# A change to a kernel

A Trainium2 kernel in raw Bass for eight cores. Each change is traced through the code before it is run; then its result is given, and at the end why.

## The inputs

From the reference program:

~~~python
kernel_name = 'mk_seq_postln_d1_jaxref_4096_3df94e'
def setup_inputs(seed: int = 0):
    np.random.seed(seed)
    _w = jnp.asarray
    def _L0_attn_setup():
        import jax, jax.numpy as jnp
        import numpy as np
        import math
        NUM_HEADS = 32
        HEAD_DIM = 128
        HIDDEN = NUM_HEADS * HEAD_DIM
        BATCH = 2
        SEQ = 2048
        def _alibi_slopes(n_heads):
            closest_pow2 = 2 ** math.floor(math.log2(n_heads))
            base = 2.0 ** (-2.0 ** (-(math.log2(closest_pow2) - 3)))
            slopes = [base ** i for i in range(1, closest_pow2 + 1)]
            if closest_pow2 != n_heads:
                extra_base = 2.0 ** (-2.0 ** (-(math.log2(2 * closest_pow2) - 3)))
                n_extra = min(closest_pow2, n_heads - closest_pow2)
                slopes += [extra_base ** i for i in range(1, 2 * n_extra + 1, 2)]
            return jnp.asarray(slopes, dtype=jnp.float32)
        key = jax.random.key(seed)
        k1, k2, k3, k4 = jax.random.split(key, 4)
        hidden_states = jax.random.normal(k1, (BATCH, SEQ, HIDDEN), dtype=jnp.float32)
        Wq = jax.random.normal(k2, (HIDDEN, HIDDEN), dtype=jnp.float32) * 0.02
        Wkv = jax.random.normal(k3, (HIDDEN, 2 * HEAD_DIM), dtype=jnp.float32) * 0.02
        Wo = jax.random.normal(k4, (HIDDEN, HIDDEN), dtype=jnp.float32) * 0.02
        return {'hidden_states': hidden_states, 'Wq': Wq, 'Wkv': Wkv, 'Wo': Wo}
    _L0_attn_in = _L0_attn_setup()
    def _L0_ffn_setup():
        import jax, jax.numpy as jnp
        import numpy as np
        H = 4096
        I = 11008
        B, S = (2, 2048)
        key = jax.random.key(seed)
        k1, k2, k3 = jax.random.split(key, 3)
        x = jax.random.normal(k1, (B, S, H), dtype=jnp.float32)
        w_gate_up = jax.random.normal(k2, (2 * I, H), dtype=jnp.float32) * 0.02
        w_down = jax.random.normal(k3, (H, I), dtype=jnp.float32) * 0.02
        return {'x': x, 'w_gate_up': w_gate_up, 'w_down': w_down}
    _L0_ffn_in = _L0_ffn_setup()
    _d = {
        "L0_attn_hidden_states": _L0_attn_in["hidden_states"],
        "L0_attn_Wq": _L0_attn_in["Wq"],
        "L0_attn_Wkv": _L0_attn_in["Wkv"],
        "L0_attn_Wo": _L0_attn_in["Wo"],
        "L0_ffn_w_gate_up": _L0_ffn_in["w_gate_up"],
        "L0_ffn_w_down": _L0_ffn_in["w_down"],
    }
    _x0 = _d["L0_attn_hidden_states"]
    _d["L0_attn_hidden_states"] = jax.random.normal(jax.random.fold_in(jax.random.key(seed), 1), (4, 2048, 4096), dtype=_x0.dtype)
    del _x0
    return _d
~~~

## The kernel

This version passes the check below. Parts that the changes do not touch are left out, as marked.

~~~python
import math
import numpy as np
import ml_dtypes
import concourse.bass as bass
import concourse.mybir as mybir
from concourse.bass_utils import run_bass_kernel_spmd
F32 = mybir.dt.float32
BF16 = mybir.dt.bfloat16
AF = mybir.ActivationFunctionType
ALU = mybir.AluOpType
B, S, H, NH, HD = 4, 2048, 4096, 32, 128
IC = H // 128
NT = S // 128
II = 11008
NJ = II // 128
EPS = 1e-5
SCALE = HD ** -0.5
NEG = -1.0e30
NCORES = 8
NTOK = 1024
NHC = 8
NBO = 8
NBD = (NJ + 3) // 4
NRES = 30
def _alibi_slopes(n_heads):
    closest_pow2 = 2 ** math.floor(math.log2(n_heads))
    base = 2.0 ** (-(2.0 ** (-(math.log2(closest_pow2) - 3))))
    slopes = [base ** i for i in range(1, closest_pow2 + 1)]
    if closest_pow2 != n_heads:
        extra_base = 2.0 ** (-(2.0 ** (-(math.log2(2 * closest_pow2) - 3))))
        n_extra = min(closest_pow2, n_heads - closest_pow2)
        slopes += [extra_base ** i for i in range(1, 2 * n_extra + 1, 2)]
    return slopes
PERM = [15 - s // 2 if s % 2 == 0 else s // 2 for s in range(NT)]
SLOPES32 = np.asarray(_alibi_slopes(NH), dtype=np.float32)
CONST_VALS = [SCALE, -1.0, 1.0, 0.0, EPS, -0.5]
_NC_CACHE = [None]
def build_program():
    nc = bass.Bass("TRN2", target_bir_lowering=False)
    XO = nc.dram_tensor("XO", [128, IC, NTOK], F32, kind="ExternalInput").ap()
    XZ = nc.dram_tensor("XZ", [2, 128, IC, 512], F32, kind="ExternalInput").ap()
    QW = nc.dram_tensor("QW", [NH, 128, IC, 128], F32, kind="ExternalInput").ap()
    KVW = nc.dram_tensor("KVW", [128, IC, 256], F32, kind="ExternalInput").ap()
    XON = nc.dram_tensor("XON", [8, 128, H], F32, kind="ExternalInput").ap()
    OW = nc.dram_tensor("OW", [NHC, 128, NH, 512], F32, kind="ExternalInput").ap()
    GATE = nc.dram_tensor("GATE", [NJ, 128, IC, 128], F32, kind="ExternalInput").ap()
    UPW = nc.dram_tensor("UPW", [NJ, 128, IC, 128], F32, kind="ExternalInput").ap()
    DWT = nc.dram_tensor("DWT", [NHC, 128, NJ, 512], F32, kind="ExternalInput").ap()
    BPAIR = nc.dram_tensor("BPAIR", [16, 128, S], F32, kind="ExternalInput").ap()
    IDENT = nc.dram_tensor("IDENT", [128, 128], BF16, kind="ExternalInput").ap()
    CONSTS = nc.dram_tensor("CONSTS", [128, len(CONST_VALS)], F32,
                            kind="ExternalInput").ap()
    xa_sp = nc.dram_tensor("xa_sp", [8, 128, H], F32, kind="Internal").ap()
    y_sp = nc.dram_tensor("y_sp", [8, 128, H], F32, kind="Internal").ap()
    h_sp = nc.dram_tensor("h_sp", [NJ, 128, NTOK], BF16, kind="Internal").ap()
    attn_sp = nc.dram_tensor("attn_sp", [NH // 2, 128, S], BF16,
                             kind="Internal").ap()
    OUT = nc.dram_tensor("OUT", [8, 128, H], F32, kind="ExternalOutput").ap()
    ident = nc.alloc_sbuf_tensor("ident", [128, 128], BF16)
    consts = nc.alloc_sbuf_tensor("consts", [128, len(CONST_VALS)], F32)
    for ci, cv in enumerate(CONST_VALS):
        nc.const_aps.register(F32, cv, consts[:, ci:ci + 1])
    def sems(name, n):
        return [nc.alloc_semaphore("s_%s%d" % (name, i)) for i in range(n)]
    s_w0, s_xp, s_qw, s_xz = sems("w0", 4), sems("xp", 16), sems("qw", 3), sems("xz", 8)
    s_bp, s_asp = sems("bp", 2), sems("asp", 2)
    s_qmm, s_qe = nc.alloc_semaphore("s_qmm"), nc.alloc_semaphore("s_qe")
    s_cst, s_kvo = nc.alloc_semaphore("s_cst"), nc.alloc_semaphore("s_kvo")
    s_kv, s_kve = nc.alloc_semaphore("s_kv"), nc.alloc_semaphore("s_kve")
    s_vt, s_vte = nc.alloc_semaphore("s_vt"), nc.alloc_semaphore("s_vte")
    s_ska, s_skb = nc.alloc_semaphore("s_ska"), nc.alloc_semaphore("s_skb")
    s_qk, s_exp = nc.alloc_semaphore("s_qk"), nc.alloc_semaphore("s_exp")
    s_ri = nc.alloc_semaphore("s_ri")
    s_tl, s_tle = nc.alloc_semaphore("s_tl"), nc.alloc_semaphore("s_tle")
    s_th, s_the = nc.alloc_semaphore("s_th"), nc.alloc_semaphore("s_the")
    s_at, s_ot = nc.alloc_semaphore("s_at"), nc.alloc_semaphore("s_ot")
    s_pv, s_ae = nc.alloc_semaphore("s_pv"), nc.alloc_semaphore("s_ae")
    s_atl, s_ow, s_xl = sems("atl", 7), sems("ow", 8), sems("xl", 4)
    s_x67, s_xr = nc.alloc_semaphore("s_x67"), nc.alloc_semaphore("s_xr")
    s_oa = nc.alloc_semaphore("s_oa")
    s_bb = nc.alloc_semaphore("s_bb")
    s_xaA, s_xaB = nc.alloc_semaphore("s_xaA"), nc.alloc_semaphore("s_xaB")
    s_spA, s_spB = nc.alloc_semaphore("s_spA"), nc.alloc_semaphore("s_spB")
    s_sp67, s_ln = nc.alloc_semaphore("s_sp67"), nc.alloc_semaphore("s_ln")
    s_gu, s_hs = sems("gu", 3), sems("hs", 2)
    s_xt, s_xca = nc.alloc_semaphore("s_xt"), nc.alloc_semaphore("s_xca")
    s_xcd = nc.alloc_semaphore("s_xcd")
    s_ff, s_si = nc.alloc_semaphore("s_ff"), nc.alloc_semaphore("s_si")
    s_hd = nc.alloc_semaphore("s_hd")
    s_hr, s_wd, s_yr = sems("hr", 7), sems("wd", 4), sems("yr", 8)
    s_ys, s_yl = sems("ys", 8), sems("yl", 8)
    s_db, s_ya = nc.alloc_semaphore("s_db"), nc.alloc_semaphore("s_ya")
    s_y = nc.alloc_semaphore("s_y")
    s_va, s_rs = nc.alloc_semaphore("s_va"), nc.alloc_semaphore("s_rs")
    s_bs = nc.alloc_semaphore("s_bs")
    s_mv, s_out = nc.alloc_semaphore("s_mv"), nc.alloc_semaphore("s_out")
    s_f1, s_f2 = nc.alloc_semaphore("s_f1"), nc.alloc_semaphore("s_f2")
    NPRE = 5
    QB = 3
    QS = 4
    NFIL = (NH - NPRE) * 2 * IC
    NUN = 256
    def fill_to(u):
        if u >= 228:
            return NFIL
        goal = int(round(NFIL / 228.0 * u))
        if u % 16 >= 12:
            goal = max(goal, (2 * (u // 16 + 2) - NPRE) * 2 * IC)
        return min(goal, NFIL)
    q_lo, q_hi = [0] * NUN, [0] * NUN
    pos = 0
    for u in range(NUN):
        q_lo[u] = pos
        pos = max(pos, min(fill_to(u + 1), (pos // IC + 1) * IC))
        q_hi[u] = pos
    q_done = [range(q_lo[u] // IC, q_hi[u] // IC) for u in range(NUN)]
    width = [128 * (PERM[u % 16] + 1) for u in range(NUN)]
    wide = [w > 1024 for w in width]
    hi_half = [False] * NUN
    n_wide = [0] * NUN
    ska_lo, ska_hi, skb_hi = [0] * NUN, [0] * NUN, [0] * NUN
    a_ska = b_ska = b_skb = cnt = 0
    a_unit = b_unit = -1
    for u in range(NUN):
        if wide[u]:
            cnt += 1
# ... lines 127 to 129 left out
        elif a_unit <= b_unit:
            ska_lo[u] = a_ska
            a_ska, a_unit = u + 1, u
        else:
            hi_half[u] = True
            ska_hi[u], skb_hi[u] = b_ska, b_skb
            b_ska, b_skb, b_unit = u + 1, 0, u
        n_wide[u] = cnt
    qw_cnt = [(i - 2) // QB + 1 for i in range(NH)]
    AB = 64 * 1024
    A0 = 16896
    def at(name, shape, dt, off):
        return nc.alloc_sbuf_tensor_at(name, shape, dt, offset=A0 + off)
# ... lines 143 to 148 left out
    QP = at("QP", [128, QS, NT, 128], BF16, 28672 + AB + QB * 8192)
    Z0 = 28672 + AB + QB * 8192 + QS * 4096
    xz0 = at("xz0", [128, IC, 512], BF16, Z0)
    xz1 = at("xz1", [128, IC, 512], BF16, Z0 + 32768)
    bp = at("bp", [128, 2, S], F32, Z0)
    attnP = at("attnP", [128, 2, 16, 128], BF16, Z0 + 16384)
    ptr = at("ptr", [128, 4, S], BF16, 12288)
    sbs = at("sbs", [128, 3, S], F32, Z0 + 32768)
# ... lines 157 to 185 left out
    YOFF = [0, 114688, 16384, 32768, 49152, 65536, 135168, 151552]
    YJ = [7, 21, 31, 39, 47, 55, 69, 77]
# ... lines 188 to 193 left out
    def yx(i):
        return yxa[:, i] if i < 6 else yxb[:, i - 6]
    def hview(j):
        if j < 14:
            return hres0[:, j]
        if j < 24:
            return hres1[:, j - 14]
        if j < 30:
            return hres2[:, j - 24]
        if j < 62:
            return hres3[:, j - 30]
        return hres4[:, j - 62]
    def xa_chunk(i, hc):
        if i < 4:
            return xaA[:, i, 512 * hc:512 * hc + 512]
        if i == 4:
            return xa4[:, 512 * hc:512 * hc + 512]
        if i == 5 and hc < 6:
            return xa5a[:, 512 * hc:512 * hc + 512]
        if i == 5:
            return xa5b[:, 512 * hc - 3072:512 * hc - 2560]
        return st67[:, i - 6]
    JOBS = ([(0, 0, 1), (1, 0, 1), (2, 0, 1), (0, 1, 2), (1, 1, 2), (2, 1, 2)]
            + [(j, 0, 2) for j in range(3, NJ)])
    NJOB = len(JOBS)
    def job_banks(k):
        if k < 6:
            b = (2 * k) % 8
            return b, b + 1
        b = 4 * (JOBS[k][0] % 2)
        return b, b + 2
    def job_free(k):
        if k < 4:
            return 0
        if k < 6:
            return k - 3
        return (4, 6)[k - 6] if k < 8 else k - 1
    xz = [xz0, xz1]
    pbuf = [pb01[:, 0], pb01[:, 1], pb23[:, 0], pb23[:, 1]]
    attnV = attnT.ap().rearrange("p z h s (r two) -> p z h (s r) two", two=2)
    Kf = Ksb.ap().rearrange("p t r -> p (t r)")
    with (
        nc.psum_tensor("ps", [128, 8 * 512], F32) as ps,
        nc.Block() as blk,
    ):
        def bank(b, n=1):
            return ps[:, b * 512:(b + n) * 512]
        vtp = ps[:, 0:2 * 512].bitcast(BF16)
        tpl = ps[:, 4 * 512:5 * 512].bitcast(BF16)
        tph = ps[:, 5 * 512:6 * 512].bitcast(BF16)
        at_b = bank(6)
        def attn_dst(g):
            c = g % 4
            if g < 56:
                return attnP[:, g // 4 % 2, 4 * c:4 * c + 4, :]
            return attnT[:, c // 2, g // 4, 4 * (c % 2):4 * (c % 2) + 4, :]
        def xt_bank(c):
            b = c % 4 if c < 16 else 6 + c % 2
            return ps[:, 512 * b:512 * b + 512].bitcast(BF16)
        def xt_dst(c):
            i, q = c // 4, c % 4
            return x2T[:, i // 4, 8 * q:8 * q + 8,
                       128 * (i % 4):128 * (i % 4) + 128]
        def qhead_evac(e, src, qh):
            i, half = qh // 2, qh % 2
            p = i // 2
            dst = QP[:, p % QS, 8 * half:8 * half + 8, :].rearrange(
                "p s (r two) -> p s r two", two=2)[:, :, :, i % 2]
            return dst, src.rearrange("p (s r) -> p s r", r=64)
        @blk.gpsimd
        def _(e):
            for g in range(4):
                c = slice(8 * g, 8 * g + 8)
                e.dma_start(kvw[:, c, :], KVW[:, c, :]).then_inc(s_w0[g], 16)
                e.dma_start(qwb[:, 0, c, :], QW[0][:, c, :]).then_inc(s_w0[g], 16)
                e.dma_start(qwb[:, 1, c, :], QW[1][:, c, :]).then_inc(s_w0[g], 16)
                for i in range(4 * g, 4 * g + 4):
                    e.dma_start(xown[:, 2 * i:2 * i + 2, :],
                                XO[:, 2 * i:2 * i + 2, :]).then_inc(s_xp[i], 16)
            e.dma_start(qwb[:, 2], QW[2]).then_inc(s_qw[2], 16)
            e.wait_ge(s_qmm, 2)
            e.dma_start(qwb[:, 0], QW[3]).then_inc(s_qw[0], 16)
            for g in range(4):
                c = slice(8 * g, 8 * g + 8)
                e.dma_start(xz0[:, c, :], XZ[0][:, c, :]).then_inc(s_xz[g], 16)
            e.wait_ge(s_qmm, 4)
            e.dma_start(qwb[:, 1], QW[4]).then_inc(s_qw[1], 16)
            for g in range(4):
                c = slice(8 * g, 8 * g + 8)
                e.dma_start(xz1[:, c, :], XZ[1][:, c, :]).then_inc(s_xz[4 + g], 16)
            for i in range(5, NH):
                e.wait_ge(s_qmm, 2 * (i - 3) + 2)
                e.dma_start(qwb[:, i % QB], QW[i]).then_inc(s_qw[i % QB], 16)
            e.wait_ge(s_qmm, 2 * NH)
            e.wait_ge(s_qk, 16 * 14)
            for n in range(NHC * NBO):
                if n >= NBO:
                    e.wait_ge(s_bb, n - NBO + 1)
                e.dma_start(owb[:, n % NBO],
                            OW[n // NBO][:, 4 * (n % NBO):4 * (n % NBO) + 4, :]
                            ).then_inc(s_ow[n % NBO], 16)
            e.wait_ge(s_spA, 16 * NHC)
            for j in range(NJ):
                if j < 3:
                    e.wait_ge(s_ln, 2 * (j + 1))
                else:
                    e.wait_ge(s_ff, j + 1)
                e.dma_start(gub[:, j % 3, 0], GATE[j]).then_inc(s_gu[j % 3], 16)
                e.dma_start(gub[:, j % 3, 1], UPW[j]).then_inc(s_gu[j % 3], 16)
            for g in range(NHC * NBD):
                hc, k = g // NBD, g % NBD
                j0, j1 = 4 * k, min(NJ, 4 * k + 4)
                if g >= 4:
                    e.wait_ge(s_db, g - 3)
                e.dma_start(wdb[:, g % 4, 0:j1 - j0, :],
                            DWT[hc][:, j0:j1, :]).then_inc(s_wd[g % 4], 16)
        @blk.sync
        def _(e):
            e.dma_start(ident[:], IDENT).then_inc(s_cst, 16)
            e.dma_start(consts[:], CONSTS).then_inc(s_cst, 16)
            e.wait_ge(s_kv, 1)
            e.dma_start(bp[:, 0], BPAIR[0]).then_inc(s_bp[0], 16)
            e.dma_start(bp[:, 1], BPAIR[1]).then_inc(s_bp[1], 16)
            for p in range(16):
                if p < 14:
                    e.wait_ge(s_ska, 16 * (p + 1))
                    e.dma_start(bp[:, p % 2], BPAIR[p + 2]).then_inc(
                        s_bp[p % 2], 16)
                    e.wait_ge(s_at, 4 * (p + 1))
                    e.dma_start(attn_sp[p], attnP[:, p % 2]).then_inc(
                        s_asp[p % 2], 16)
            e.wait_ge(s_qmm, 2 * NH)
            for i in range(14):
                e.wait_ge(s_asp[i % 2], 16 * (i // 2 + 1))
                e.dma_start(attnT[:, :, i].rearrange("p z s r -> p z (s r)"),
                            attn_sp[i].rearrange("p (z c) -> p z c", z=2)
                            ).then_inc(s_atl[i // 2], 16)
            e.wait_ge(s_pv, NUN)
            e.wait_ge(s_at, 64)
            for i in range(4):
                e.dma_start(xaA[:, i, 0:1024], XON[i][:, 0:1024]).then_inc(
                    s_xl[0], 16)
            e.dma_start(xa4[:, 0:1024], XON[4][:, 0:1024]).then_inc(s_xl[1], 16)
            e.dma_start(xa5a[:, 0:1024], XON[5][:, 0:1024]).then_inc(s_xl[1], 16)
            e.dma_start(st67[:], XON[6:8, :, 0:512].rearrange("i p c -> p i c")
                        ).then_inc(s_x67, 16)
            for i in range(4):
                e.dma_start(xaA[:, i, 1024:H], XON[i][:, 1024:H]).then_inc(
                    s_xl[2], 16)
            e.dma_start(xa4[:, 1024:H], XON[4][:, 1024:H]).then_inc(s_xl[3], 16)
            e.dma_start(xa5a[:, 1024:3072], XON[5][:, 1024:3072]).then_inc(
                s_xl[3], 16)
            e.dma_start(xa5b[:], XON[5][:, 3072:H]).then_inc(s_xl[3], 16)
            for hc in range(1, NHC):
                e.wait_ge(s_sp67, 16 * hc)
# ... lines 349 to 360 left out
            for i in range(7):
                dst = (hres3[:, 8 * i:8 * i + 8] if i < 4
                       else hres4[:, 8 * i - 32:8 * i - 24])
                e.dma_start(dst, h_sp[NRES + 8 * i:NRES + 8 * i + 8].rearrange(
                    "j p n -> p j n")).then_inc(s_hr[i], 16)
            for hc in range(NHC):
# ... lines 367 to 382 left out
        def _(e):
            for ic in range(IC):
# ... lines 385 to 389 left out
                for sg in range(2):
                    mm = e.matmul(bank(sg), kvw[:, ic, 0:128],
                                  xown[:, ic, sg * 512:(sg + 1) * 512],
                                  start=st, stop=sp)
                for sg in range(2):
                    mm = e.matmul(bank(2 + sg), kvw[:, ic, 128:256],
                                  xown[:, ic, sg * 512:(sg + 1) * 512],
                                  start=st, stop=sp)
                if sp:
                    mm.then_inc(s_kvo, 1)
                for h in range(2):
                    for sg in range(2):
                        mm = e.matmul(bank(4 + 2 * h + sg), qwb[:, h, ic, :],
                                      xown[:, ic, sg * 512:(sg + 1) * 512],
                                      start=st, stop=sp)
                        if sp:
                            mm.then_inc(s_qmm, 1)
            def q_pre(i):
                e.wait_ge(s_qw[i % QB], 16 * qw_cnt[i])
                b0 = 4 if i % 2 == 0 else 6
                e.wait_ge(s_qe, 2 * (i - 2) + 2)
                for sg in range(2):
                    for ic in range(IC):
                        mm = e.matmul(bank(b0 + sg), qwb[:, i % QB, ic, :],
                                      xown[:, ic, sg * 512:(sg + 1) * 512],
                                      start=ic == 0, stop=ic == IC - 1)
                    mm.then_inc(s_qmm, 1)
            def kv_other(z):
                e.wait_ge(s_kve, 16 if z == 0 else 32)
                for ic in range(IC):
                    if ic % 8 == 0:
                        e.wait_ge(s_xz[4 * z + ic // 8], 16)
                    st, sp = ic == 0, ic == IC - 1
                    e.matmul(bank(2 * z), kvw[:, ic, 0:128], xz[z][:, ic, :],
                             start=st, stop=sp)
                    mm = e.matmul(bank(2 * z + 1), kvw[:, ic, 128:256],
                                  xz[z][:, ic, :], start=st, stop=sp)
                mm.then_inc(s_kv, 1)
# ... lines 428 to 430 left out
            q_pre(4)
            kv_other(1)
            e.wait_ge(s_cst, 32)
            e.wait_ge(s_kve, 36)
            for t in range(16):
                mm = e.transpose(vtp[:, t * 128:(t + 1) * 128], vT[:, t, :],
                                 ident[:])
            mm.then_inc(s_vt, 1)
            for u in range(NUN + 10):
                if u < NUN:
                    p, t = u // 16, u % 16
                    w = width[u]
                    if u == 0:
                        e.wait_ge(s_vte, 1)
                    if t == 0:
                        e.wait_ge(s_qe, 4 * (p + 1))
                    if wide[u] or not hi_half[u]:
                        if ska_lo[u] > 0:
                            e.wait_ge(s_ska, ska_lo[u])
                        for a in range(0, min(w, 1024), 512):
                            b = min(a + 512, w)
                            mm = e.matmul(ps[:, a:b], QP[:, p % QS, t, :],
                                          Kf[:, a:b], start=True, stop=True)
                    if wide[u] or hi_half[u]:
                        if ska_hi[u] > 0:
                            e.wait_ge(s_ska, ska_hi[u])
                        if skb_hi[u] > 0:
                            e.wait_ge(s_skb, skb_hi[u])
                        lo = 1024 if wide[u] else 0
                        for a in range(lo, w, 512):
                            b = min(a + 512, w)
                            mm = e.matmul(ps[:, 1024 - lo + a:1024 - lo + b],
                                          QP[:, p % QS, t, :],
                                          Kf[:, a:b], start=True, stop=True)
                    mm.then_inc(s_qk, 1)
                    for n in range(q_lo[u], q_hi[u]):
                        i, half, ic = NPRE + n // 64, n // IC % 2, n % IC
                        if ic == 0:
                            if half == 0:
                                e.wait_ge(s_qw[i % QB], 16 * qw_cnt[i])
                            e.wait_ge(s_qe, 2 * i + half)
                        mm = e.matmul(bank(7), qwb[:, i % QB, ic, :],
                                      xown[:, ic, half * 512:(half + 1) * 512],
                                      start=ic == 0, stop=ic == IC - 1)
                        if ic == IC - 1:
                            mm.then_inc(s_qmm, 1)
                if 0 <= u - 2 < NUN:
                    v = u - 2
                    nb = PERM[v % 16] + 1
                    e.wait_ge(s_exp, v + 1)
                    if v > 0:
                        e.wait_ge(s_tle, v)
                    else:
                        e.wait_ge(s_qe, 10)
                    for k in range(min(nb, 8)):
                        mm = e.transpose(tpl[:, k * 128:(k + 1) * 128],
                                         pbuf[v % 4][:, k * 128:(k + 1) * 128],
                                         ident[:])
                    mm.then_inc(s_tl, 1)
                    if nb > 8:
# ... lines 491 to 493 left out
                        if g >= 0:
                            e.wait_ge(s_at, g + 1)
                        for k in range(8, nb):
                            mm = e.transpose(tph[:, (k - 8) * 128:(k - 7) * 128],
                                             pbuf[v % 4][:, k * 128:(k + 1) * 128],
                                             ident[:])
                        mm.then_inc(s_th, 1)
                if u >= 9 and u % 4 == 1 and u // 4 - 2 < 64:
                    g = u // 4 - 2
                    e.wait_ge(s_ae, g + 1)
                    e.wait_ge(s_the, min(NUN // 2, 2 * g + 4))
                    if g > 0:
                        e.wait_ge(s_at, g)
                    for c in range(4):
                        mm = e.transpose(tph[:, c * 128:(c + 1) * 128],
                                         at4[:, g % 2, c * 128:(c + 1) * 128],
                                         ident[:])
                    mm.then_inc(s_ot, 1)
                if 0 <= u - 3 < NUN:
                    v = u - 3
                    g, c = v // 4, v % 4
                    nb = PERM[v % 16] + 1
                    e.wait_ge(s_tle, v + 1)
                    if nb > 8:
                        e.wait_ge(s_the, n_wide[v])
                    if c == 0 and g >= 1:
                        e.wait_ge(s_ae, g)
                    for k in range(nb):
                        mm = e.matmul(at_b[:, c * 128:(c + 1) * 128],
                                      ptr[:, v % 4, k * 128:(k + 1) * 128],
                                      Vsb[:, k, :],
                                      start=k == 0, stop=k == nb - 1)
                    mm.then_inc(s_pv, 1)
            def o_block(n, half):
                hc, k = n // NBO, n % NBO
                if half == 0:
                    e.wait_ge(s_ow[n % NBO], 16 * (n // NBO + 1))
                    if hc == 0 and k < 7:
                        e.wait_ge(s_atl[k], 32)
                    if hc == 0 and k == 7:
                        e.wait_ge(s_at, 64)
                    if k == 0 and hc > 0:
                        e.wait_ge(s_xaA, hc)
                elif k == 0 and hc > 0:
                    e.wait_ge(s_xaB, hc)
                for hh in range(4 * k, 4 * k + 4):
                    for i in range(4):
                        mm = e.matmul(
                            bank(4 * half + i),
                            attnV[:, half, hh // 2, 128 * i:128 * i + 128,
                                  hh % 2],
                            owb[:, n % NBO, hh - 4 * k, :],
                            start=hh == 0, stop=hh == NH - 1)
                if half == 1:
                    mm.then_inc(s_bb, 1)
                elif k == NBO - 1:
                    mm.then_inc(s_oa, 1)
            e.wait_ge(s_ska, NUN)
            e.wait_ge(s_skb, NUN // 2)
            o_block(0, 0)
            e.wait_ge(s_ae, 64)
            e.wait_ge(s_tle, NUN)
            e.wait_ge(s_the, NUN // 2)
            e.wait_ge(s_at, 64)
            e.wait_ge(s_qe, 2 * NH)
            for hc in range(NHC - 1):
                if hc > 0:
# ... lines 561 to 567 left out
            def xn_transposes(c):
                n = c // 2
                e.wait_ge(s_ln, n + 1)
                if c < 16:
                    if c < 4:
                        e.wait_ge(s_xaA, NHC)
                    else:
                        e.wait_ge(s_xca, c - 3)
                elif c < 18:
                    e.wait_ge(s_xaB, NHC)
                elif c % 2 == 0:
                    e.wait_ge(s_xca, 16 + (c - 16) // 2)
                else:
                    e.wait_ge(s_xcd, (c - 16) // 2)
                for k in range(8):
# ... lines 583 to 592 left out
            for k in range(NJOB):
# ... lines 594 to 605 left out
                for ic in range(IC):
                    if 1 <= k <= 2 and ic % 8 == 4:
                        c = 16 + 8 * (k - 1) + 2 * (ic // 8)
                        xn_transposes(c)
                        xn_transposes(c + 1)
                    for sg in range(sa, sb):
                        e.matmul(bank(gb + sg - sa), gub[:, j % 3, 0, ic, :],
                                 x2T[:, sg, ic, :],
                                 start=ic == 0, stop=ic == IC - 1)
                    for sg in range(sa, sb):
                        mm = e.matmul(bank(ub + sg - sa), gub[:, j % 3, 1, ic, :],
                                      x2T[:, sg, ic, :],
                                      start=ic == 0, stop=ic == IC - 1)
                mm.then_inc(s_ff, 1)
            def d_block(g, half):
                hc, k = g // NBD, g % NBD
                if half == 0:
                    e.wait_ge(s_wd[g % 4], 16 * (g // 4 + 1))
                    if k == 0:
                        if hc == 0:
                            e.wait_ge(s_hd, NJOB - 1)
                        else:
                            e.wait_ge(s_y, 8 * hc - 4)
                elif k == 0:
                    if hc == 0:
                        e.wait_ge(s_hd, NJOB)
                    else:
                        e.wait_ge(s_y, 8 * hc)
                for j in range(4 * k, min(NJ, 4 * k + 4)):
                    if hc == 0 and half == 0 and j >= NRES and (j - NRES) % 8 == 0:
                        e.wait_ge(s_hr[(j - NRES) // 8], 16)
                    for i in range(4 * half, 4 * half + 4):
                        mm = e.matmul(bank(i), hview(j)[:, 128 * i:128 * i + 128],
                                      wdb[:, g % 4, j - 4 * k, :],
                                      start=j == 0, stop=j == NJ - 1)
# ... lines 641 to 651 left out
        def _(e):
# ... lines 653 to 671 left out
            for u in range(NUN + 4):
# ... lines 673 to 686 left out
                if u < NUN:
# ... lines 688 to 690 left out
                    off = 1024 if hi_half[u] else 0
                    e.wait_ge(s_qk, u + 1)
                    if u >= 3:
                        e.wait_ge(s_exp, u - 2)
# ... lines 695 to 717 left out
            def moments(i0):
                for i in range(i0, i0 + 4):
                    mm = e.bn_aggr(mv[:, i, :], st6[:, i])
                mm.then_inc(s_va, 1)
            def norm(dst, src, i):
                return e.tensor_scalar(dst, src, mv[:, i, 0:1], rstd[:, i:i + 1],
                                       ALU.subtract, ALU.mult)
            for hc in range(NHC):
                if hc == 0:
                    e.wait_ge(s_xl[0], 64)
                if hc == 2:
                    e.wait_ge(s_xl[2], 64)
                e.wait_ge(s_oa, hc + 1)
                for i in range(4):
                    mm = e.tensor_tensor(xa_chunk(i, hc), bank(i),
                                         xa_chunk(i, hc), ALU.add)
                mm.then_inc(s_xaA, 1)
# ... lines 735 to 747 left out
                if hc == 0:
                    e.wait_ge(s_xl[1], 32)
                if hc == 2:
                    e.wait_ge(s_xl[3], 48)
                e.wait_ge(s_x67, 16 * (hc + 1))
                e.wait_ge(s_bb, NBO * (hc + 1))
                for i in range(4, 8):
                    mm = e.tensor_tensor(xa_chunk(i, hc), bank(i),
                                         xa_chunk(i, hc), ALU.add)
                mm.then_inc(s_xaB, 1)
# ... lines 758 to 764 left out
            for n in range(8, 16):
# ... lines 766 to 771 left out
                if n == 12:
                    e.wait_ge(s_xr, 16)
                dst = xn[n % 2]
                c = slice(2048 * (n % 2), 2048 * (n % 2) + 2048)
                if n < 10:
                    mm = norm(dst[:], xa4[:, c], i)
                elif n == 10:
                    mm = norm(dst[:], xa5a[:, 0:2048], i)
                elif n == 11:
                    norm(dst[:, 0:1024], xa5a[:, 2048:3072], i)
                    mm = norm(dst[:, 1024:2048], xa5b[:], i)
                else:
                    mm = norm(dst[:], xr67[:, i - 6, c], i)
                mm.then_inc(s_ln, 1)
            for c in (29, 31):
# ... lines 787 to 791 left out
            for k in range(NJOB):
# ... lines 793 to 796 left out
                if j < NRES:
                    dst = hview(j)
                else:
                    dst = hb[:, j % 2]
                    if j >= NRES + 2:
                        e.wait_ge(s_hs[j % 2], 16 * ((j - NRES) // 2))
                e.tensor_tensor(dst[:, 512 * sa:512 * sb], sgb[:, k % 2, 0:w],
                                bank(ub, sb - sa), ALU.mult).then_inc(s_hd, 1)
            for hc in range(NHC):
                for i in range(8):
# ... lines 807 to 809 left out
                for half in range(2):
                    if half == 0:
                        e.wait_ge(s_ya, hc + 1)
                    else:
                        e.wait_ge(s_db, NBD * (hc + 1))
                    for i in range(4 * half, 4 * half + 4):
                        dst = ybuf[i][:, 3584:H] if hc == NHC - 1 else yx(i)
                        e.tensor_tensor(dst, bank(i), yx(i), ALU.add).then_inc(
                            s_y, 1)
                    e.drain()
                    for i in range(4 * half, 4 * half + 4):
                        dst = ybuf[i][:, 3584:H] if hc == NHC - 1 else yx(i)
                        e.bn_stats(st6[:, i, hc], dst).then_inc(s_bs, 1)
                    if hc < NHC - 1:
                        continue
                    e.drain()
                    moments(4 * half)
                    e.wait_ge(s_rs, 3 + half)
                    for i in range(4 * half, 4 * half + 4):
                        e.scalar_tensor_tensor(nmr[:, i:i + 1], mv[:, i, 0:1], -1.0,
                                               rstd[:, i:i + 1], ALU.mult,
                                               ALU.mult).then_inc(s_mv, 1)
                        e.wait_ge(s_yl[i], 16)
                        norm(ybuf[i][:, 0:2048], ybuf[i][:, 0:2048], i).then_inc(
                            s_f1, 1)
        @blk.scalar
        def _(e):
            for qh in range(2 * NPRE):
                e.wait_ge(s_qmm, qh + 1)
                i = qh // 2
                b0 = 4 if i % 2 == 0 else 6
                dst, src = qhead_evac(e, bank(b0 + qh % 2), qh)
                e.activation(dst, src, AF.Copy, scale=SCALE).then_inc(s_qe, 1)
            for u in range(NUN + 10):
                if 0 <= u - 2 < NUN and wide[u - 2]:
                    v = u - 2
                    w = width[v]
                    e.wait_ge(s_th, n_wide[v])
                    if v >= 4:
                        e.wait_ge(s_pv, v - 3)
                    e.copy(ptr[:, v % 4, 1024:w], tph[:, 0:w - 1024]).then_inc(
                        s_the, 1)
                if u >= 9 and u % 4 == 1 and u // 4 - 2 < 64:
                    g = u // 4 - 2
                    e.wait_ge(s_ot, g + 1)
                    if g % 4 == 0 and 8 <= g < 56:
                        e.wait_ge(s_asp[g // 4 % 2], 16 * (g // 8))
                    if g == 56:
                        e.wait_ge(s_qmm, 2 * NH)
                    e.copy(attn_dst(g), tph[:, 0:512].rearrange(
                        "p (s r) -> p s r", r=128)).then_inc(s_at, 1)
                if u >= NUN:
                    continue
                w = width[u]
                sl = u % 3
                for qh in q_done[u]:
                    qq = 2 * NPRE + qh
                    e.wait_ge(s_qmm, qq + 1)
                    if qq // 4 >= QS:
                        e.wait_ge(s_qk, 16 * (qq // 4 - QS + 1))
                    dst, src = qhead_evac(e, bank(7), qq)
                    e.activation(dst, src, AF.Copy,
                                 scale=SCALE).then_inc(s_qe, 1)
                if wide[u]:
                    e.wait_ge(s_skb, n_wide[u])
                    m = stat[:, sl, 1:2]
                else:
                    e.wait_ge(s_ska, u + 1)
                    m = stat[:, sl, 0:1]
                if u >= 4:
                    e.wait_ge(s_tl, u - 3)
                    if wide[u]:
                        e.wait_ge(s_th, n_wide[u] - 2)
                e.activation(pbuf[u % 4][:, 0:w], sbs[:, sl, 0:w], AF.Exp,
                             bias=m, scale=-1.0,
                             accum_out=srow[:, u % 16:u % 16 + 1]
                             ).then_inc(s_exp, 1)
            def inv_std(i0, n):
                e.wait_ge(s_va, n)
                e.activation(lnv[:, i0:i0 + 4], mv[:, i0:i0 + 4, 1], AF.Ln,
                             bias=EPS)
                e.drain()
                e.activation(rstd[:, i0:i0 + 4], lnv[:, i0:i0 + 4], AF.Exp,
                             scale=-0.5).then_inc(s_rs, 1)
            for hc in range(NHC):
                c = slice(512 * hc, 512 * hc + 512)
# ... lines 896 to 912 left out
            for k in range(NJOB):
# ... lines 914 to 917 left out
                if k >= 2:
                    e.wait_ge(s_hd, k - 1)
                e.activation(sgb[:, k % 2, 0:w], bank(gb, sb - sa),
                             AF.Silu).then_inc(s_si, 1)
                if k < 2:
# ... lines 923 to 932 left out
            for i in range(8):
# ... lines 934 to 937 left out
                e.activation(ybuf[i][:, 2048:H], ybuf[i][:, 2048:H], AF.Identity,
                             bias=nmr[:, i:i + 1], scale=rstd[:, i:i + 1]
                             ).then_inc(s_f2, 1)
                e.wait_ge(s_f2, i + 1)
# ... lines 942 to 945 left out
def _stage_weights(Wq, Wkv, Wo, w_gate_up, w_down):
    QW = np.ascontiguousarray(
        Wq.reshape(IC, 128, NH, 128).transpose(2, 1, 0, 3))
    KVW = np.ascontiguousarray(Wkv.reshape(IC, 128, 256).transpose(1, 0, 2))
    OW = np.ascontiguousarray(
        Wo.reshape(NH, 128, NHC, 512).transpose(2, 1, 0, 3))
    GATE = np.ascontiguousarray(
        w_gate_up[:II].reshape(NJ, 128, IC, 128).transpose(0, 3, 2, 1))
    UPW = np.ascontiguousarray(
        w_gate_up[II:].reshape(NJ, 128, IC, 128).transpose(0, 3, 2, 1))
    DWT = np.ascontiguousarray(
# ... lines 957 to 972 left out
def _own_idx(half):
    return (np.asarray(PERM)[:, None] * 128 + 64 * half
            + np.arange(64)[None, :]).ravel()
def kernel(L0_attn_hidden_states, L0_attn_Wq, L0_attn_Wkv, L0_attn_Wo,
# ... lines 977 to 983 left out
    QW, KVW, OW, GATE, UPW, DWT = _stage_weights(Wq, Wkv, Wo, Wgu, Wd)
    IDENT = np.eye(128, dtype=ml_dtypes.bfloat16)
    CONSTS = np.ascontiguousarray(
        np.broadcast_to(np.asarray(CONST_VALS, dtype=np.float32),
                        (128, len(CONST_VALS))))
    BP = [_bpair_table(0), _bpair_table(1)]
    IDX = [_own_idx(0), _own_idx(1)]
    OTH = [np.sort(IDX[1]), np.sort(IDX[0])]
    in_maps = []
    for c in range(NCORES):
        b, half = c // 2, c % 2
        xT = hid[b].T
        XON = np.ascontiguousarray(hid[b][IDX[half]].reshape(8, 128, H))
        XO = np.ascontiguousarray(
            xT[:, IDX[half]].reshape(IC, 128, NTOK).transpose(1, 0, 2))
        XZ = np.ascontiguousarray(
# ... lines 1000 to 1010 left out
    for c in range(NCORES):
        b, half = c // 2, c % 2
        O = np.asarray(res.results[c]["OUT"])
# ... lines 1014 to 1016 left out
~~~

## The check

Each version is built for the chip and then run in the instruction-level simulator with its race detector on. The run must end, and the outputs must be finite and agree with the reference within bounds. A version can fail by a data race, a semaphore race, a deadlock, NaN or inf, wrong values, a read of memory that it has not written, or a refusal by the build. The simulator fills memory that was never written with NaN and refuses most reads of bytes that still belong to an earlier tile. The race detector takes semaphore waits and drains, with what follows from them, as order. Queue order serves between TensorE's matmuls and transposes, except in the row-tile case below; on another engine it does not order a compute instruction's write after an earlier compute instruction's read, whatever the distance. It also counts as data races, when nothing orders them, two engines on one PSUM bank and 32-partition quadrant, reads included; two matmuls from different row tiles of one tiling mode into one bank and quadrant; and two Pool instructions in which different Q7 cores both read or both write the same 16 partitions, the cores being counted from each operand's start partition. A wait on an engine's compute instruction covers its earlier compute instructions. Most reads of SBUF or PSUM bytes last written under another tensor's name are refused, padding included.

## Change 1, to the kernel above

~~~diff
--- before.py
+++ after.py
@@ -75,7 +75,7 @@
     s_th, s_the = nc.alloc_semaphore("s_th"), nc.alloc_semaphore("s_the")
     s_at, s_ot = nc.alloc_semaphore("s_at"), nc.alloc_semaphore("s_ot")
     s_pv, s_ae = nc.alloc_semaphore("s_pv"), nc.alloc_semaphore("s_ae")
-    s_atl, s_ow, s_xl = sems("atl", 7), sems("ow", 8), sems("xl", 4)
+    s_atl, s_ow, s_xl = sems("atl", 8), sems("ow", 8), sems("xl", 4)
     s_x67, s_xr = nc.alloc_semaphore("s_x67"), nc.alloc_semaphore("s_xr")
     s_oa = nc.alloc_semaphore("s_oa")
     s_bb = nc.alloc_semaphore("s_bb")
@@ -100,12 +100,15 @@
     QS = 4
     NFIL = (NH - NPRE) * 2 * IC
     NUN = 256
+    QSEQ = [(i, half) for i in range(NPRE, NH - 2) for half in range(2)]
+    QSEQ += [(NH - 2, 0), (NH - 1, 0), (NH - 2, 1), (NH - 1, 1)]
     def fill_to(u):
-        if u >= 228:
+        if u >= 246:
             return NFIL
-        goal = int(round(NFIL / 228.0 * u))
+        goal = int(round(NFIL / 246.0 * u))
         if u % 16 >= 12:
-            goal = max(goal, (2 * (u // 16 + 2) - NPRE) * 2 * IC)
+            goal = max(goal, min(NFIL - 2 * IC,
+                                 (2 * (u // 16 + 2) - NPRE) * 2 * IC))
         return min(goal, NFIL)
     q_lo, q_hi = [0] * NUN, [0] * NUN
     pos = 0
@@ -244,7 +247,7 @@
         at_b = bank(6)
         def attn_dst(g):
             c = g % 4
-            if g < 56:
+            if g < 60:
                 return attnP[:, g // 4 % 2, 4 * c:4 * c + 4, :]
             return attnT[:, c // 2, g // 4, 4 * (c % 2):4 * (c % 2) + 4, :]
         def xt_bank(c):
@@ -254,8 +257,7 @@
             i, q = c // 4, c % 4
             return x2T[:, i // 4, 8 * q:8 * q + 8,
                        128 * (i % 4):128 * (i % 4) + 128]
-        def qhead_evac(e, src, qh):
-            i, half = qh // 2, qh % 2
+        def qhead_evac(e, src, i, half):
             p = i // 2
             dst = QP[:, p % QS, 8 * half:8 * half + 8, :].rearrange(
                 "p s (r two) -> p s r two", two=2)[:, :, :, i % 2]
@@ -314,16 +316,16 @@
             e.wait_ge(s_kv, 1)
             e.dma_start(bp[:, 0], BPAIR[0]).then_inc(s_bp[0], 16)
             e.dma_start(bp[:, 1], BPAIR[1]).then_inc(s_bp[1], 16)
-            for p in range(16):
+            for p in range(15):
                 if p < 14:
                     e.wait_ge(s_ska, 16 * (p + 1))
                     e.dma_start(bp[:, p % 2], BPAIR[p + 2]).then_inc(
                         s_bp[p % 2], 16)
-                    e.wait_ge(s_at, 4 * (p + 1))
-                    e.dma_start(attn_sp[p], attnP[:, p % 2]).then_inc(
-                        s_asp[p % 2], 16)
+                e.wait_ge(s_at, 4 * (p + 1))
+                e.dma_start(attn_sp[p], attnP[:, p % 2]).then_inc(
+                    s_asp[p % 2], 16)
             e.wait_ge(s_qmm, 2 * NH)
-            for i in range(14):
+            for i in range(15):
                 e.wait_ge(s_asp[i % 2], 16 * (i // 2 + 1))
                 e.dma_start(attnT[:, :, i].rearrange("p z s r -> p z (s r)"),
                             attn_sp[i].rearrange("p (z c) -> p z c", z=2)
@@ -443,7 +445,9 @@
                     if u == 0:
                         e.wait_ge(s_vte, 1)
                     if t == 0:
-                        e.wait_ge(s_qe, 4 * (p + 1))
+                        e.wait_ge(s_qe, min(4 * (p + 1), 2 * NH - 2))
+                    if u == 248:
+                        e.wait_ge(s_qe, 2 * NH)
                     if wide[u] or not hi_half[u]:
                         if ska_lo[u] > 0:
                             e.wait_ge(s_ska, ska_lo[u])
@@ -464,11 +468,12 @@
                                           Kf[:, a:b], start=True, stop=True)
                     mm.then_inc(s_qk, 1)
                     for n in range(q_lo[u], q_hi[u]):
-                        i, half, ic = NPRE + n // 64, n // IC % 2, n % IC
+                        i, half = QSEQ[n // IC]
+                        ic = n % IC
                         if ic == 0:
                             if half == 0:
                                 e.wait_ge(s_qw[i % QB], 16 * qw_cnt[i])
-                            e.wait_ge(s_qe, 2 * i + half)
+                            e.wait_ge(s_qe, 2 * NPRE + n // IC)
                         mm = e.matmul(bank(7), qwb[:, i % QB, ic, :],
                                       xown[:, ic, half * 512:(half + 1) * 512],
                                       start=ic == 0, stop=ic == IC - 1)
@@ -531,6 +536,7 @@
                     if hc == 0 and k < 7:
                         e.wait_ge(s_atl[k], 32)
                     if hc == 0 and k == 7:
+                        e.wait_ge(s_atl[7], 16)
                         e.wait_ge(s_at, 64)
                     if k == 0 and hc > 0:
                         e.wait_ge(s_xaA, hc)
@@ -838,9 +844,17 @@
                 e.wait_ge(s_qmm, qh + 1)
                 i = qh // 2
                 b0 = 4 if i % 2 == 0 else 6
-                dst, src = qhead_evac(e, bank(b0 + qh % 2), qh)
+                dst, src = qhead_evac(e, bank(b0 + qh % 2), i, qh % 2)
                 e.activation(dst, src, AF.Copy, scale=SCALE).then_inc(s_qe, 1)
             for u in range(NUN + 10):
+                for m in q_done[u] if u < NUN else ():
+                    i, half = QSEQ[m]
+                    e.wait_ge(s_qmm, 2 * NPRE + m + 1)
+                    if i // 2 >= QS:
+                        e.wait_ge(s_qk, 16 * (i // 2 - QS + 1))
+                    dst, src = qhead_evac(e, bank(7), i, half)
+                    e.activation(dst, src, AF.Copy,
+                                 scale=SCALE).then_inc(s_qe, 1)
                 if 0 <= u - 2 < NUN and wide[u - 2]:
                     v = u - 2
                     w = width[v]
@@ -852,9 +866,9 @@
                 if u >= 9 and u % 4 == 1 and u // 4 - 2 < 64:
                     g = u // 4 - 2
                     e.wait_ge(s_ot, g + 1)
-                    if g % 4 == 0 and 8 <= g < 56:
+                    if g % 4 == 0 and 8 <= g < 60:
                         e.wait_ge(s_asp[g // 4 % 2], 16 * (g // 8))
-                    if g == 56:
+                    if g == 60:
                         e.wait_ge(s_qmm, 2 * NH)
                     e.copy(attn_dst(g), tph[:, 0:512].rearrange(
                         "p (s r) -> p s r", r=128)).then_inc(s_at, 1)
@@ -862,14 +876,6 @@
                     continue
                 w = width[u]
                 sl = u % 3
-                for qh in q_done[u]:
-                    qq = 2 * NPRE + qh
-                    e.wait_ge(s_qmm, qq + 1)
-                    if qq // 4 >= QS:
-                        e.wait_ge(s_qk, 16 * (qq // 4 - QS + 1))
-                    dst, src = qhead_evac(e, bank(7), qq)
-                    e.activation(dst, src, AF.Copy,
-                                 scale=SCALE).then_inc(s_qe, 1)
                 if wide[u]:
                     e.wait_ge(s_skb, n_wide[u])
                     m = stat[:, sl, 1:2]
~~~

### Trace

1. The hunks in order:
   - `s_atl` grows from 7 to 8.
   - `QSEQ` is new, and `fill_to` stretches from 228 to 246 with a cap of `NFIL - 2 * IC`.
   - `attn_dst` spills pair 14 to `attnP` (`g < 60`).
   - `qhead_evac` takes `(i, half)`.
   - The sync engine stores and reloads 15 pairs, not 14.
   - PE waits `min(4 * (p + 1), 2 * NH - 2)` on `s_qe` at t==0, and 64 at u==248.
   - The fill takes `(i, half)` from `QSEQ` and waits `2 * NPRE + n // IC`.
   - `o_block` k==7 also waits `s_atl[7]`.
   - ScalarE's Q evacuation moves to the front of its iteration.
   - The `s_asp` wait extends to g<60, and the `s_qmm` wait moves to g==60.

2. Semaphore count: the printed list totals 142, below the 256 on the core, of which some are reserved. `s_atl[i // 2]` with i=14 gives index 7, which exists.

3. Fill schedule. NFIL = 27*64 = 1728, in 54 groups of 32. `QSEQ` has 25*2+4 = 54 entries: m=50 is (30,0), 51 is (31,0), 52 is (30,1), 53 is (31,1). The slope is 7.024 per unit.
   - Near p=15: fill_to(235)=1651. At u=235, fill_to(236) is max(1658, min(1664, 1728)) = 1664, so m=51 ends at u=235.
   - fill_to(242) is 1700, clipped at the boundary to 1696, so m=52 ends at u=241.
   - fill_to(245)=1721 and fill_to(246)=1728, so m=53 ends at u=245.
   - For p=14 the goal from u+1=220 is 1600. From about 1538 it takes two trips (1568 at u=219, 1600 at u=220), before u=224.
   - For p=13 the goal is 1472 against about 1426 at 203, also within the four trips available.

   Every unit stops at a group boundary, so a unit never finishes one group and starts another.

4. Does the weaker wait at u=240 let PE read unwritten Q? `s_qe` is 10 + (m+1) after group m, so 62 means m=51 is evacuated: half 0 of heads 30 and 31. `dst` is `QP[:, p % QS, 8 * half:8 * half + 8, :]`, so half 0 fills t=0..7. Units 240..247 read exactly t=0..7. Unit 248 waits for 64, which covers half 1. ScalarE's later writes to t=8..15 are disjoint from the slots PE reads meanwhile. For p=14 the wait is 60, reached after m=49, (29,1). Each head writes its own `i % 2` lanes, so the reordering only changes times.

5. Overwriting old Q: pair 15 takes slot 3, last used by pair 11, units 176..191. The evacuation waits `s_qk >= 16*(15-4+1) = 192`, which covers those reads. An early case, head 8: P=4, wait 16, and its groups finish around u=32, so the wait can be met.

6. Weights for the interleaved tail: head 30 is in qwb slot 0, head 31 in slot 1. Pool loads 30 after `s_qmm >= 56` (head 27 complete) and 31 after 58 (head 28 complete). m=49 brings `s_qmm` to 60, so neither load depends on the interleaved groups. `qw_cnt` is 10 for both, matching loads 3,6..30 and 4,7..31. Half 1 of both heads needs no fresh wait because `half == 0` of the same head waited earlier on PE. Nothing reloads the slots until Pool has seen `s_qmm >= 64`, after which `owb` starts; `s_qk >= 224` accompanies it as before.

7. Bank 7: group m waits `s_qe >= 10+m`, meaning all earlier groups are evacuated. For m=0 that is 10. The matmul's increment reaches ScalarE through `s_qmm >= 2*NPRE+m+1`. This is the same handshake as `2*i+half`, renumbered for the tail. The O projection's later wait `s_qe >= 64` covers m=53.

8. Can moving the evacuation to the front of ScalarE iteration u close a cycle? It now waits for PE's fill in iteration u before the `ptr` copy for v=u-2, the attention copy and exp u.
   - To reach that fill PE must finish iteration u-1. There it wants exp of v=u-3 (ScalarE iteration u-3) and, for PV of v=u-4, `s_the` from ScalarE iteration u-2.
   - The output transpose at U=4g+9 wants 2g+4 wide evacuations. Wide units are the even ones, so the last is 4g+6, copied in ScalarE iteration 4g+8 = U-1. With U=u-1 that is iteration u-2.
   - The later `s_at` wait for bank 5 at PE u-1 refers to a copy no later than ScalarE u-2.
   - PE's scores for u need DVE at most at unit u-1, whose `s_exp` wait is u-3, exp of unit u-4.

   None needs ScalarE iteration u or later. At the tail, PE 248 wants ScalarE 245's front, which itself wants only PE 245's fill. Lines 491-493 and parts of the DVE loop are unseen, but the diff leaves them alone.

9. Pair 14 through `attnP` slot 0. ScalarE at g=56 waits `s_asp[0] >= 16*7 = 112`: stores 0,2,..,12 have landed. Groups 56..59 then fill the slot; `s_at >= 60` releases the store of p=14.

   Could two stores in flight on `s_asp[0]` satisfy the i=12 reload wait of 112 early? The DMA page of the Trainium skill warns that partial completions of a later DMA can fill such a count. Here store 14 is issued only after `s_at` 60, which follows ScalarE's own wait for 112, so store 12 is complete first. The i=14 wait is 128, equal to eight stores. Slot 1 has seven stores, and i=13 waits 112.

   The sync loop now holds until group 59, but PE, ScalarE and DVE need nothing new from sync in the interval: the last `bp` load goes out at p=13, ahead of that wait.

10. Reload target: `attnT[:, :, 14]` waits `s_qmm >= 64`, so if it shares bytes with `xown` the last fill read at u=245 is done. Direct writes start at g=60, ScalarE u=249, after its `s_qmm >= 64`. Pair 15 and reload 14 are distinct slices. The flattened order (z, s, r) is what attnP's 16 slots hold, since c//2 is z and 4*(c%2) the offset.

    Later overwriting of `attnP` by sync's XON loads comes after sync's own wait on store 14 (128), plus `s_pv` and `s_at`.

11. Readers: k=7 uses hh 28..31, pairs 14 and 15. `s_atl[7] >= 16` covers the one reload and `s_at >= 64` the direct writes. Half 1 follows on PE. k<7 still waits 32 for two reloads each.

12. Python details: `for m in q_done[u] if u < NUN else ()` parses, and `m` is reassigned to the `stat` slice before exp. `qhead_evac` has both callers updated, and its ScalarE operands (PSUM in, SBUF out) are of the old kind.

13. Weighing: no fault was met. The riskiest new access is PE reading pair 15's Q at u=240 with half 1 missing; the 62 wait plus the 64 wait at u=248 closes it. Next is the shared `s_asp[0]`, closed by the g=56 wait under `8 <= g < 60`. The forecast is a pass, with residual doubt in the unseen layout lines.

Verdict before the run: it passes the check (chance of passing: 90 in 100).

### Result

The version passed the check. It also gave the right result on a Trainium2 chip.

## Why change 1 passed

A near version deadlocked:

~~~text
DeadlockException: Deadlock detected!
simulate(): machine quiescent with 5 timeline(s) still parked — deadlock:
  Core 0: ACT waits for PE, PE waits for ACT.
  Core 0: ACT is stuck at I-34624 (EventSemaphore, just before kernel.py:872): s_qmm (Sem135) is 61 and must be >= 64. PE I-10166 (Matmult, kernel.py:477) would add 1, but comes 25 instructions after I-10141, where PE is stuck; 2 more instructions would add to it.
  Core 0: PE is stuck at I-10141 (EventSemaphore, just before kernel.py:502): s_at (Sem152) is 56 and must be >= 57. ACT I-34625 (TensorCopy, kernel.py:872) would add 1, but comes 1 instruction after I-34624, where ACT is stuck; 7 more instructions would add to it.
[cut]
~~~

From that version to this one (the hunks that bear on the fault; 2 others are left out):

~~~diff
--- before.py
+++ after.py
@@ -248,5 +248,5 @@
         def attn_dst(g):
             c = g % 4
-            if g < 56:
+            if g < 60:
                 return attnP[:, g // 4 % 2, 4 * c:4 * c + 4, :]
             return attnT[:, c // 2, g // 4, 4 * (c % 2):4 * (c % 2) + 4, :]
@@ -317,14 +317,14 @@
             e.dma_start(bp[:, 0], BPAIR[0]).then_inc(s_bp[0], 16)
             e.dma_start(bp[:, 1], BPAIR[1]).then_inc(s_bp[1], 16)
-            for p in range(16):
+            for p in range(15):
                 if p < 14:
                     e.wait_ge(s_ska, 16 * (p + 1))
                     e.dma_start(bp[:, p % 2], BPAIR[p + 2]).then_inc(
                         s_bp[p % 2], 16)
-                    e.wait_ge(s_at, 4 * (p + 1))
-                    e.dma_start(attn_sp[p], attnP[:, p % 2]).then_inc(
-                        s_asp[p % 2], 16)
+                e.wait_ge(s_at, 4 * (p + 1))
+                e.dma_start(attn_sp[p], attnP[:, p % 2]).then_inc(
+                    s_asp[p % 2], 16)
             e.wait_ge(s_qmm, 2 * NH)
-            for i in range(14):
+            for i in range(15):
                 e.wait_ge(s_asp[i % 2], 16 * (i // 2 + 1))
                 e.dma_start(attnT[:, :, i].rearrange("p z s r -> p z (s r)"),
@@ -866,7 +867,7 @@
                     g = u // 4 - 2
                     e.wait_ge(s_ot, g + 1)
-                    if g % 4 == 0 and 8 <= g < 56:
+                    if g % 4 == 0 and 8 <= g < 60:
                         e.wait_ge(s_asp[g // 4 % 2], 16 * (g // 8))
-                    if g == 56:
+                    if g == 60:
                         e.wait_ge(s_qmm, 2 * NH)
                     e.copy(attn_dst(g), tph[:, 0:512].rearrange(
~~~

The riskiest line is ScalarE's `e.wait_ge(s_qmm, 2 * NH)` ahead of the direct `attnT` copies. Stretching `fill_to` to 246 moves the end of the last Q group (m=53) to PE unit 245. The wait now stands under `if g == 60:`, ScalarE u=249. By then ScalarE has already waited for the same count, 64, to evacuate m=53 at the front of u=245, so no cycle can pass through it.

The near version kept `if g == 56:`, u=233. Its message has ACT stuck needing `s_qmm` 64 with 61, which is 10 plus 51 groups (m=0..50); m=51 ends at unit 235. PE is stuck needing `s_at` 57, which only the copy behind ACT's wait gives; the PE wait is `e.wait_ge(s_at, g + 1)` before the wide transposes of unit 232, at PE unit 234: the other wait for 57, `e.wait_ge(s_at, g)` with g=57, stands at PE unit 237, where m=51 would already have raised `s_qmm` to 62. The fill that would raise `s_qmm` follows it.

The unchanged kernel kept the wait at g=56 safely because its fill ended at unit 227.

This version sends groups 56..59 through `attnP` (`g < 60`), and sync stores and reloads pair 14, so no direct write needs 64 before u=249. The deciding rule, in-order queues with crossed waits, is shown by the code and the message.

The trace in hindsight. The forecast was right. Steps 3 and 10 hold the deciding numbers: last fill at u=245, direct copies from u=249. Step 10 used them only for overlap with `xown`; step 8's cycle search covered the moved evacuation and never tested the relocated `s_qmm` wait as a cycle.

Step 3, "Every unit stops at a group boundary", is false: unit 234 stops at 1651, inside a group; units merely never cross a boundary. Step 5, "finish around u=32", is inexact: head 8's groups end at units 31 and 36.

Step 8 left lines 491-493 and parts of the DVE loop unseen; step 10 left the `attnT` layout conditional. The result settles both for this version.

To carry over. When producer work on one in-order queue is stretched later, recompute the unit at which every wait on its final count stands, and check that the consumer's queue does not hold, behind that wait, an increment the producer needs first.
